# A change to a kernel

A Trainium2 kernel in raw Bass. Each change is traced through the code before it is run; then its result is given, and at the end why.

## The inputs

From the reference program:

~~~python
kernel_name = 'mk_prb_d2_jaxref_r8_8b8ce5'
~~~

The reference program's inputs, by name, type and shape:

~~~text
L0_attn_x: float32 [8, 512, 128]
L0_attn_w_qkv: float32 [384, 128]
L0_attn_b_qkv: float32 [384]
L0_attn_w_out: float32 [128, 128]
L0_attn_b_out: float32 [128]
L0_ffn_Ws1: float32 [128, 64]
L0_ffn_Ws2: float32 [64, 128]
L0_ffn_W1: float32 [8, 128, 64]
L0_ffn_W2: float32 [8, 64, 128]
L0_ffn_Wr: float32 [128, 8]
L1_attn_w_in: float32 [384, 128]
L1_attn_w_out: float32 [128, 128]
L1_attn_beta: float32 [16, 11]
L1_ffn_gamma_light: float32 [128]
L1_ffn_wq_light: float32 [128, 512]
L1_ffn_wkv_light: float32 [128, 1024]
L1_ffn_wo_light: float32 [512, 128]
L1_ffn_q_routing_token: float32 [128]
L1_ffn_kv_routing_token: float32 [128]
L1_ffn_gamma_heavy: float32 [128]
L1_ffn_wq_heavy: float32 [128, 512]
L1_ffn_wkv_heavy: float32 [1024, 128]
L1_ffn_wo_heavy: float32 [512, 128]
~~~

## The kernel

This version passes the check below. Parts that the changes do not touch are left out, as marked.

~~~python
import math
from contextlib import ExitStack
import concourse.bass as bass
from concourse import mybir
from concourse.alu_op_type import AluOpType as ALU
ACT = mybir.ActivationFunctionType
F32 = mybir.dt.float32
BF16 = mybir.dt.bfloat16
I32 = mybir.dt.int32
AX = mybir.AxisListType
P = 128
B, S, D = 8, 512, 128
T = S // P
H0, HD0 = 16, 8
NEG = -1e30
# ... lines 16 to 21 left out
class Chain:
    def __init__(self, eng, sem, turn=0, per=0):
        self.eng, self.sem, self.base, self.per, self.n = eng, sem, turn * per, per, 0
    def __call__(self, ins, held=None):
        self.n += 1
        ins.then_inc(self.sem, 1)
        self.eng.wait_ge(self.sem, self.base + self.n)
# ... lines 29 to 36 left out
    for _ in range(2):
# ... lines 38 to 40 left out
class Mem:
    def __init__(self, nc, ctx, phase=""):
        self.nc, self.ctx, self.phase, self.sems = nc, ctx, phase, []
    def sb(self, name, shape, dt=F32):
        return self.ctx.enter_context(self.nc.sbuf_tensor(self.phase + name, shape, dt))
    def sem(self, name):
        sem = self.ctx.enter_context(self.nc.semaphore(self.phase + name))
        self.sems.append(sem.num)
        return sem
LATE_LOADS = 11
BETA_FACTOR = (1.0, 1.0, 1.0, 4.0, 1.0, 4.0, 1.0, 4.0, 1.0, 8.0, 2.0)
# ... lines 52 to 175 stand in the diff
    return max(value, 1) if isinstance(value, int) else value
def pipelined(eng, turn, plan):
    for i in range(-2, B):
        turn(i, plan(i >= 0, -1 <= i < B - 1, i < B - 2, i), i % 2)
MAX_UNITS = [(3, (h,)) for h in range(4)] + [(2, (h,)) for h in range(4)] + [(1, (0, 1)), (1, (2, 3)), (0, (0, 1, 2, 3))]
GROUPS = H0 // 4
N_MAX = GROUPS * len(MAX_UNITS)
EXP_UNITS = ([[(h, 0, 0)] for h in range(4)] + [[(h, 1, 0), (h, 3, 3 * P)] for h in range(4)]
             + [[(h, 2, 0), (h + 1, 2, 2 * P)] for h in (0, 2)])
N_GRP = len(EXP_UNITS)
N_EXP = GROUPS * N_GRP
SLOTS = 3
PT_SLOTS = 8
QUAD_ENDS = (3, 7, 9)
QUADS = len(QUAD_ENDS)
N_PV = GROUPS * QUADS
# ... lines 192 to 201 stand in the diff
        return 1 if idx[0] < N_MAX // 2 else 0
    if name in ("parts", "minus_max"):
        return 1 if idx[0] < GROUPS // 2 else 0
    return AHEAD[name]
def l0_plan(p2, p1, front, i=None):
# ... lines 207 to 212 stand in the diff
    step = (end - first) / N_MAX
    for half, wanted in ((1, p2), (0, p1)):
        for k in range(N_MAX // 2) if wanted else ():
            put(first + (k + (1 - half) * N_MAX // 2) * step, "max", half * N_MAX // 2 + k)
# ... lines 217 to 228 left out
    if p2:
        first, end = L0_AT["scores"]
# ... lines 231 to 239 left out
def layer0(nc, g, w):
    with ExitStack() as ctx:
        m = Mem(nc, ctx, "l0_")
        ps = g.ps
# ... lines 244 to 251 left out
        qS, kS = g.qS, g.kS
# ... lines 253 to 260 left out
        mpart_full = m.sb("mpart", [P, T, P], BF16)
        mpart = mpart_full[:, :, 0:12].rearrange("p t (c h) -> p t c h", c=3)
        mT = m.sb("mT", [12, S], BF16)
        PT = m.sb("PT", [P, PT_SLOTS, S])
# ... lines 265 to 268 left out
        (xn_made, turned, xnT_made, qk_proj, full_made, rest_made, second_made, split, stored, laid, laid_late,
         v_proj, v_made, h_proj, relu, squared, l_proj, l_made, scored, maxed, m_made, m_turned, mT_made, mlaid,
         st_made, exped, pv_done, OT_made, OT_turned, o_made, o_turned, oT_made, acc_made, x_made, x_bias, xnT_kept) = loop_sems = tuple(
            m.sem(n) for n in (
# ... lines 273 to 275 left out
        rows_set, rows_laid, v_set, m_clear, bq_made, dch_pre, dch_post, held = (
            m.sem(n) for n in "rows_set rows_laid v_set m_clear bq_made dch_pre dch_post held".split())
        BANK_M, BANK_S, BANK_O = 7, 2, 5
        BANKS_MAX = (0, 1, 6)
        by_feature = nc.dram_tensor("by_feature", [2, 3, P, S], BF16).ap()
        LOADS = 2 * len(Q_PART) + 1
# ... lines 282 to 302 stand in the diff
                        sp.wait_ge(split, upto(b, 2, n + 1))
                        sp.wait_ge(laid, upto(b, 16 * LOADS, 0))
                        sp.wait_ge(laid_late, upto(b, 16 * LOADS, 0))
                        sp.dma_start(by_feature[n].rearrange("c p s -> p c s"), part[:, n, :, :]).then_inc(stored, 16)
                    elif name == "lay_out":
# ... lines 308 to 311 left out
                        sp.dma_start(qS[a][ROW_MAX:ROW_MAX + 3, half, :], none[:].to_broadcast([3, H0 // 2, S])).then_inc(landed, 16)
                        for rows, side, parts in ((qS[a], 0, Q_PART), (kS[a], 1, K_PART)):
                            for r, c in enumerate(parts):
                                sp.dma_start(rows[HD0 * r:HD0 * r + HD0, half, :],
                                             by_feature[side, c].rearrange("(h d) s -> d h s", d=HD0)[:, half, :]).then_inc(landed, 16)
            pipelined(sp, turn, l0_plan)
# ... lines 318 to 335 stand in the diff
                    n = idx[0] if idx else 0
                    if name == "hidden":
                        pool.wait_ge(relu, upto(b, 1, 1))
                        pool.wait_ge(acc_made, upto(b - 1, 1, 0))
                        pool.tensor_tensor(h2[1 - a][:], hr[:], hr[:], ALU.mult).then_inc(squared, 1)
# ... lines 341 to 345 left out
                    elif name == "turn":
                        pool.wait_ge(xnT_made, upto(b, 1, 1))
                        pool.sem_inc(held, 1)
                        pool.tensor_copy(g.xnT_all[:, bass.ds(b * S, S)], xnT[:]).then_inc(xnT_kept, 1)
# ... lines 350 to 356 stand in the diff
                    name, *idx = [step for step in l0_plan(i > 0, i >= 0, i < B - 1) if step[0] in EMPTIED][-1]
                    before.append((name, i - 1 + ahead(name, idx), idx[0] if idx else 0))
                for name, *idx in plan:
                    b = i + ahead(name, idx)
                    n = idx[0] if idx else 0
                    if name in EMPTIED:
                        for last, of, k in before:
                            sem, per = EMPTIED[last]
                            pe.wait_ge(sem, upto(of, per, k + 1))
                        before = [(name, b, n)]
                    if name == "turn":
                        pe.wait_ge(xn_made, upto(b, 1, 1))
# ... lines 369 to 376 stand in the diff
                            ins = pe.matmul(ps[:, BANK_M, t * P:(t + 1) * P], lhsT=xnT[:, t * P:(t + 1) * P], rhs=g.wt[:, 2, :],
# ... lines 378 to 383 stand in the diff
                            ins = pe.matmul(ps[:, BANK_M, t * 8:(t + 1) * 8], lhsT=xnT[:, t * P:(t + 1) * P], rhs=g.wr[:],
                                            start=True, stop=True)
                        ins.then_inc(l_proj, 1)
                    elif name == "max":
# ... lines 388 to 393 stand in the diff
                        if n == N_MAX // 2:
                            pe.wait_ge(laid_late, upto(b, 16 * LOADS, 16 * LOADS))
                        pe.wait_ge(maxed, upto(b, N_MAX, n - 2))
                        bank = BANKS_MAX[(b * N_MAX + n) % 3]
                        q, k = qS[b % 2], kS[b % 2]
# ... lines 399 to 425 left out
                    elif name == "weigh":
                        grp, quad = divmod(n, QUADS)
# ... lines 428 to 433 left out
                        first = grp * N_GRP + (QUAD_ENDS[quad - 1] + 1 if quad else 0)
                        parts = [(kt, hh, u, c) for u in range(first, end + 1) for hh, kt, c in EXP_UNITS[u % N_GRP]]
# ... lines 436 to 449 left out
                    elif name == "out_project":
                        pe.wait_ge(oT_made, upto(b, 1, 1))
                        pe.wait_ge(squared, upto(b, 1, 1))
                        for t in range(T):
                            out = ps[:, BANK_M, t * P:(t + 1) * P]
                            pe.matmul(out, lhsT=oT[:, t * P:(t + 1) * P], rhs=g.wt[:, 3, :], start=True, stop=False)
                            ins = pe.matmul(out, lhsT=h2[a][:, t * P:(t + 1) * P], rhs=g.ws2[:], start=False, stop=True)
                        ins.then_inc(acc_made, 1)
# ... lines 458 to 463 stand in the diff
                for name, *idx in plan:
                    b = i + ahead(name, idx)
                    n = idx[0] if idx else 0
                    if name == "turn":
                        act.wait_ge(turned, upto(b, 1, 1))
                        act.wait_ge(l_proj, upto(b, 1, 0))
                        act.wait_ge(xnT_kept, upto(b, 1, 0))
                        act.copy(xnT[:], ps[:, BANK_M, :]).then_inc(xnT_made, 1)
# ... lines 472 to 478 left out
                    elif name == "split" and idx[1] == 0:
                        act.wait_ge(rest_made, upto(b, 2, n + 1))
                        act.copy(part[:, n, 1, :], rest[:]).then_inc(second_made, 1)
# ... lines 482 to 485 left out
                    elif name == "minus_max":
                        act.wait_ge(m_turned, upto(b, GROUPS, n + 1))
                        act.wait_ge(mlaid, upto(b, 16 * GROUPS, 16 * n))
                        act.copy(mT[:], ps[:, BANK_M, :].bitcast(BF16)[0:12, 0:S]).then_inc(mT_made, 1)
                    elif name == "scores":
                        act.wait_ge(st_made, upto(b, N_EXP, n + 1))
                        act.wait_ge(pv_done, upto(b, N_PV, quad_of(n - PT_SLOTS) + 1))
                        act.activation(PT[:, n % PT_SLOTS, :], ps[:, BANK_S + n % SLOTS, :], ACT.Exp).then_inc(exped, 1)
                    elif name == "weigh" and n % QUADS == QUADS - 1:
# ... lines 495 to 497 left out
                        act.copy(OT[:], ps[:, BANK_O, :]).then_inc(OT_made, 1)
                    elif name == "out_turn":
                        act.wait_ge(o_turned, upto(b, 1, 1))
                        act.wait_ge(acc_made, upto(b, 1, 0))
                        act.copy(oT[:], ps[:, BANK_M, :]).then_inc(oT_made, 1)
# ... lines 503 to 508 stand in the diff
                for name, *idx in plan:
# ... lines 510 to 517 stand in the diff
                        for t in range(T):
# ... lines 519 to 524 stand in the diff
                        dve.wait_ge(turned, upto(b, 1, 0))
                        for t in range(T):
                            ins = dve.tensor_scalar(xn[:, t, :], g.xs[:, bass.ds(b * T + t, 1), :], mv[:, t, 0:1],
                                                    rstd[:, 1, t:t + 1], ALU.subtract, ALU.mult)
                        ins.then_inc(xn_made, 1)
                    elif name == "split" and idx[1] == 0:
                        dve.wait_ge(full_made, upto(b, 2, n + 1))
                        dve.wait_ge(split, upto(b, 2, n))
                        dve.tensor_tensor(rest[:], full[:], part[:, n, 0, :], ALU.subtract).then_inc(rest_made, 1)
                    elif name == "split":
# ... lines 535 to 541 stand in the diff
                            ins = dve.tensor_tensor(va[1 - a][:, t, :, 0:HD0],
                                                    ps[:, BANK_M, t * P:(t + 1) * P].rearrange("p (h d) -> p h d", h=H0),
                                                    g.bv[:].rearrange("p (h d) -> p h d", h=H0), ALU.add)
                        ins.then_inc(v_made, 1)
                    elif name == "logits":
# ... lines 547 to 549 left out
                    elif name == "max":
                        grp, u = divmod(n, len(MAX_UNITS))
                        qt, heads = MAX_UNITS[u]
# ... lines 553 to 575 left out
                    elif name == "out_project":
                        dve.wait_ge(acc_made, upto(b, 1, 1))
                        dve.wait_ge(x_bias, upto(b, 1, 1))
                        x_b = g.xs[:, bass.ds(b * T, T), :]
                        dve.tensor_tensor(x_b, ps[:, BANK_M, :].rearrange("p (t d) -> p t d", t=T), x_b,
# ... lines 581 to 586 stand in the diff
        m = Mem(nc, ctx, "gt_")
        top = m.sb("top8", [P, N, 8])
        d = m.sb("gate_d", [P, 4, N])
        total = m.sb("gate_total", [P, 1])
        topped, exped, dch, counted, summed, flagged = (m.sem(n) for n in "topped exped dch counted summed flagged".split())
        block = ctx.enter_context(nc.Block())
        @block.vector
        def _(dve):
            link = Chain(dve, dch)
            for t in range(N):
                ins = dve.max(top[:, t, :], g.logits[:, t, :])
            link(ins)
            dve.tensor_tensor(d[:, 0, :], top[:, :, 1], top[:, :, 0], ALU.subtract).then_inc(topped, 1)
            dve.wait_ge(exped, 1)
            link(dve.tensor_scalar(d[:, 2, :], d[:, 1, :], 1.0, None, ALU.add))
            link(dve.reciprocal(d[:, 3, :], d[:, 2, :]))
            link(dve.tensor_scalar(d[:, 3, :], d[:, 3, :], 1.0, None, ALU.is_ge))
            link(dve.tensor_tensor(g.gate[:], g.logits[:], top[:, :, 0:1].to_broadcast([P, N, 8]), ALU.is_equal))
            link(dve.tensor_tensor(g.gate[:], g.gate[:],
                                   d[:, 3, :].rearrange("p (n a) -> p n a", a=1).to_broadcast([P, N, 8]), ALU.mult))
            dve.tensor_reduce(total[:], g.gate[:], AX.XY, ALU.add).then_inc(counted, 1)
            dve.wait_ge(summed, 1)
            dve.tensor_copy(g.any_gate[:], g.ps[:, 0, 0:1]).then_inc(flagged, 1)
            dve.wait_ge(flagged, 1)
        @block.scalar
        def _(act):
            act.wait_ge(topped, 1)
            act.activation(d[:, 1, :], d[:, 0, :], ACT.Exp).then_inc(exped, 1)
        @block.sync
        def _(sp):
            sp.wait_ge(g.late_loaded, 16 * LATE_LOADS)
        @block.gpsimd
        def _(pool):
            pool.sem_clear(g.spent_sems)
        @block.tensor
        def _(pe):
            pe.wait_ge(counted, 1)
            pe.matmul(g.ps[:, 0, 0:1], lhsT=g.ones[:], rhs=total[:], start=True, stop=True).then_inc(summed, 1)
def routed_experts(nc, g):
    with ExitStack() as ctx:
        m = Mem(nc, ctx, "ex_")
        ps = g.ps
# ... lines 629 to 636 left out
        block = ctx.enter_context(nc.Block())
        @block.sync
        def _(sp):
            for turns in (added, g_turned, gated, squared, y_made):
                sp.sem_inc(turns, 1)
        @block.gpsimd
        def _(pool):
            with pool.If(pool.value_load(g.any_gate[0:1, 0:1]) > 0):
                pool.memset(esel[:], 1.0).then_inc(e_set, 1)
                pool.wait_ge(e_set, 1)
                pool.affine_select(out=esel[:], in_=esel[:], compare_op=ALU.is_equal, fill=0.0, base=0,
                                   pattern=[[-2, 4], [-1, 2], [0, 64]], channel_multiplier=1).then_inc(e_set, 1)
        @block.tensor
        def _(pe):
            with pe.If(pe.value_load(g.any_gate[0:1, 0:1]) > 0):
                pe.wait_ge(e_set, 2)
                with pe.Fori(0, B) as i:
                    pe.wait_ge(gate_copied, i + 1)
                    for t in range(T):
                        ins = pe.transpose(ps[0:8, 0, t * P:(t + 1) * P], gate[:, t, :], g.ident[:])
                    ins.then_inc(g_turned, 1)
                    pe.wait_ge(gT_made, i + 1)
                    for c in range(4):
                        pe.wait_ge(squared, i * 4 + c + 1)
                        pe.matmul(ps[:, 1 + c % 2, :], lhsT=g.w1[:, 2 * c:2 * c + 2, :],
                                  rhs=g.xnT_all[:, bass.ds(i * S, S)], start=True, stop=True).then_inc(h_made, 1)
                        pe.wait_ge(gated, i * 4 + c + 1)
                        pe.matmul(ps[:, 3 + c % 2, :], lhsT=esel[:, c, :, :], rhs=gT[:], start=True,
                                  stop=True).then_inc(spread, 1)
                    pe.wait_ge(gated, i * 4 + 4 + 1)
                    pe.wait_ge(added, i + 1)
                    for t in range(T):
                        for c in range(4):
                            ins = pe.matmul(ps[:, 5, t * P:(t + 1) * P], lhsT=r2[:, c, t * P:(t + 1) * P], rhs=g.w2[:, c, :],
                                            start=c == 0, stop=c == 3)
                    ins.then_inc(y_made, 1)
        @block.scalar
        def _(act):
            with act.If(act.value_load(g.any_gate[0:1, 0:1]) > 0):
                with act.Fori(0, B) as i:
                    act.wait_ge(g_turned, i + 2)
                    act.copy(gT[:], ps[0:8, 0, :]).then_inc(gT_made, 1)
                    for c in range(4):
                        act.wait_ge(h_made, i * 4 + c + 1)
                        act.wait_ge(gated, i * 4 + 1)
                        act.activation(r[:, c, :], ps[:, 1 + c % 2, :], ACT.Relu).then_inc(relu_made, 1)
        @block.vector
        def _(dve):
            with dve.If(dve.value_load(g.any_gate[0:1, 0:1]) > 0):
                with dve.Fori(0, B) as i:
                    dve.wait_ge(g_turned, i + 1)
                    dve.tensor_copy(gate[:], g.gate[:, bass.ds(i * T, T), :]).then_inc(gate_copied, 1)
                    dve.wait_ge(y_made, i + 1)
                    for c in range(4):
                        dve.wait_ge(relu_made, i * 4 + c + 1)
                        dve.tensor_tensor(r2[:, c, :], r[:, c, :], r[:, c, :], ALU.mult).then_inc(squared, 1)
                        dve.wait_ge(spread, i * 4 + c + 1)
                        dve.wait_ge(squared, i * 4 + c + 2)
                        dve.tensor_tensor(r2[:, c, :], r2[:, c, :], ps[:, 3 + c % 2, :], ALU.mult).then_inc(gated, 1)
                    dve.wait_ge(y_made, i + 2)
                    x_b = g.xs[:, bass.ds(i * T, T), :]
                    dve.tensor_tensor(x_b, ps[:, 5, :].rearrange("p (t d) -> p t d", t=T), x_b, ALU.add).then_inc(added, 1)
                dve.wait_ge(added, B + 1)
KEEP = (256, 128)
# ... lines 701 to 705 left out
ROUTES = 2 * B
# ... lines 707 to 709 left out
PICKED = {B - 4: 9, B - 3: 9, B - 2: 10, B - 1: PICKS - 28}
CUT_TURNS = B - 4
def routing_slots(i):
# ... lines 713 to 722 left out
    else:
        first = sum(count for turn, count in PICKED.items() if turn < i)
# ... lines 725 to 778 left out
def layer1(nc, g):
    HL, HDL = 8, 64
    with ExitStack() as ctx:
        m = Mem(nc, ctx, "l1_")
        ps = g.ps
# ... lines 784 to 804 left out
        PT = m.sb("PT", [P, 2, S])
# ... lines 806 to 818 left out
        var, rstd, norm, fine, tmp = (ob[:, 2, k * B * T:(k + 1) * B * T] for k in range(5))
# ... lines 820 to 846 left out
        DONE = {"turn_xn": xn_turned, "turn_xr": xr_turned, "cheb_k": k_proj, "cheb_q": q_proj, "cheb_v": v_proj,
                "local_q": lq_proj, "local_k": lk_proj, "local_v": lv_proj, "sum_keys": kv_prod, "cheb_out": c_out,
                "cheb_project": c_proj}
        EMPTIED = {"turn_xn": (xnT_made, 1), "turn_xr": (xlT_made, 1), "cheb_k": (raw_made, 2), "cheb_q": (raw_made, 2),
# ... lines 851 to 864 left out
        block = ctx.enter_context(nc.Block())
# ... lines 866 to 876 left out
        def _(sp):
            for sem in loop_sems:
                sp.sem_inc(sem, PRIME)
            for b in range(B):
                sp.wait_ge(s_out, b + 1)
                sp.dma_start(g.s_dram[:, b, :], s_rows[b]).then_inc(s_stored, 16)
            def turn(i, plan, a):
                for name, n in plan:
                    if name == "fetch":
                        sp.wait_ge(s_stored, 16 * B)
                        sp.dma_start(s[:], g.s_dram.rearrange("r b (e n) -> (r b e) n", e=8)).then_inc(s_loaded, 16)
                    elif name == "score":
                        sp.wait_ge(score_made, 1)
                        sp.dma_start(g.sc_dram.rearrange("r (e n) -> (r e) n", e=8), E[:]).then_inc(score_out, 16)
                        sp.wait_ge(score_out, 16)
                        sp.dma_start(sc[:], g.sc_dram).then_inc(score_in, 16)
            pipelined(sp, turn, l1_plan)
        @block.gpsimd
        def _(pool):
            pool.memset(tk[:, 0, :, :], 1.0).then_inc(ones_set, 1)
            pool.memset(tq[:, 0, :], 1.0).then_inc(ones_set, 1)
            for a in range(2):
                pool.memset(lv[a][:], 1.0).then_inc(ones_set, 1)
            pool.memset(minus[:], -ROOT2).then_inc(ones_set, 1)
# ... lines 901 to 1144 left out
        def _(dve):
# ... lines 1146 to 1173 left out
            def turn(i, plan, a):
                nxt = 1 - a
                link = chains.setdefault(i < 0, Chain(dve, dch_pre if i < 0 else dch_post))
                for name, n in plan:
# ... lines 1178 to 1322 left out
                    elif name == "pick":
# ... lines 1324 to 1326 left out
                        rows = slice(0, ROUTES) if n < KEEP[1] // 8 else slice(0, B)
# ... lines 1328 to 1353 left out
def heavy(nc, g, out):
    HL, HDL = 8, 64
    NK, NQ = KEEP
    KT = NK // P
    with ExitStack() as ctx:
        m = Mem(nc, ctx, "hv_")
        ps = g.ps
# ... lines 1361 to 1370 left out
        PT = m.sb("PT", [P, 2, KT, S])
# ... lines 1372 to 1384 left out
        DONE = {"gather": (gathered, xg_made, 1), "turn_xg": (xg_turned, xgT_made, 1), "turn_pick": (pick_turned, pickT_made, 1),
                "kept_q": (q_proj, q_made, 1), "kept_k": (k_proj, k_made, 2), "kept_v": (v_proj, v_made, 2),
                "scatter": (scattered, x_made, 1)}
        block = ctx.enter_context(nc.Block())
# ... lines 1389 to 1391 left out
        def _(sp):
            for sem in loop_sems:
                sp.sem_inc(sem, PRIME)
            def turn(i, plan, a):
                for name, n in plan:
                    b = batch_of(i, name)
                    if name == "scatter":
                        sp.wait_ge(x_made, upto(b, 1, 1))
                        sp.dma_start(out[bass.ds(b, 1)].rearrange("b (t p) d -> p (b t) d", p=P),
                                     g.xs[:, bass.ds(b * T, T), :]).then_inc(stored, 16)
            pipelined(sp, turn, heavy_plan)
            sp.wait_ge(stored, 16 * B)
        @block.gpsimd
        def _(pool):
            for a in range(2):
                pool.memset(v[a][:], 1.0).then_inc(ones_set, 1)
        @block.tensor
        def _(pe):
            def turn(i, plan, a):
                last = {} if i < 0 else {BANK["scatter", 0]: ("scatter", 0, i - 1)}
                for name, n in plan:
                    b = batch_of(i, name)
                    if name in DONE:
                        bank = BANK[name, n]
                        if bank in last:
                            of, k_last, b_last = last[bank]
                            _, emptied, per = DONE[of]
# ... lines 1419 to 1439 left out
                    elif name == "kept_k":
                        for c in range(2):
                            first = (2 * n + c) * P
# ... lines 1443 to 1453 left out
                    if name == "scores":
# ... lines 1455 to 1458 left out
                        rows = slice(64 * n, 64 * n + 64)
# ... lines 1460 to 1495 left out
        def _(act):
            def turn(i, plan, a):
                nxt = 1 - a
                for name, n in plan:
                    b = batch_of(i, name)
                    if name in ("gather", "turn_xg", "kept_q", "kept_k"):
                        done, _, per = DONE[name]
# ... lines 1503 to 1532 left out
        def _(dve):
            dve.wait_ge(ones_set, 2)
            chains = {}
            def turn(i, plan, a):
# ... lines 1537 to 1585 left out
class Shared:
    def __init__(self, nc, ctx):
        m = Mem(nc, ctx)
        self.ps = ctx.enter_context(nc.psum_tensor("ps", [P, 8, 512], F32))
        self.xs = m.sb("xs", [P, B * T, P])
        self.ident = m.sb("ident", [P, P])
        self.identb = m.sb("identb", [P, P], BF16)
        self.maskb = m.sb("maskb", [P, 2, P], BF16)
        self.ones = m.sb("ones", [P, P])
        self.blk = m.sb("blk", [P, P])
        self.iota = m.sb("iota", [P, 256])
        self.mbeta = m.sb("mbeta", [P, 11, 32])
        self.wt = m.sb("wt", [P, 7, P])
        self.wout4 = m.sb("wout4", [P, 4, P])
        self.wkh, self.wvh = m.sb("wkh", [P, 512]), m.sb("wvh", [P, 512])
        self.ws1, self.ws2, self.wr = m.sb("ws1", [P, P]), m.sb("ws2", [P, P]), m.sb("wr", [P, 8])
        self.w1, self.w2 = m.sb("w1", [P, 8, 64]), m.sb("w2", [P, 4, P])
        self.bqkv, self.bv, self.bo = m.sb("bqkv", [P, 3]), m.sb("bv", [P, P]), m.sb("bo", [P, P])
        self.gl, self.gh, self.tok = m.sb("gl", [P, 1]), m.sb("gh", [P, 1]), m.sb("tok", [P, 2])
        self.wql, self.wkvl, self.wol = m.sb("wql", [P, 512]), m.sb("wkvl", [P, 1024]), m.sb("wol", [P, 4, P])
        self.wqh, self.woh = m.sb("wqh", [P, 512]), m.sb("woh", [P, 4, P])
        self.logits = m.sb("logits", [P, B * T, 8])
# ... lines 1608 to 1610 left out
        self.spent_sems = range(0)
        self.x_loaded, self.late_loaded = m.sem("x_loaded"), m.sem("late_loaded")
# ... lines 1613 to 1617 left out
def build(nc, w, out):
    with ExitStack() as ctx:
        g = Shared(nc, ctx)
        with ExitStack() as first:
# ... lines 1622 to 1628 stand in the diff
        layer1(nc, g)
        heavy(nc, g, out)
_INS = ['L0_attn_x', 'L0_attn_w_qkv', 'L0_attn_b_qkv', 'L0_attn_w_out', 'L0_attn_b_out', 'L0_ffn_Ws1', 'L0_ffn_Ws2',
        'L0_ffn_W1', 'L0_ffn_W2', 'L0_ffn_Wr', 'L1_attn_w_in', 'L1_attn_w_out', 'L1_attn_beta', 'L1_ffn_gamma_light',
        'L1_ffn_wq_light', 'L1_ffn_wkv_light', 'L1_ffn_wo_light', 'L1_ffn_q_routing_token',
# ... lines 1634 to 1648 left out
~~~

## The check

Each version is built for the chip and then run in the instruction-level simulator with its race detector on. The run must end, and the outputs must be finite and agree with the reference within bounds. A version can fail by a data race, a semaphore race, a deadlock, NaN or inf, wrong values, a read of memory that it has not written, or a refusal by the build. The simulator fills memory that was never written with NaN and refuses most reads of bytes that still belong to an earlier tile.

## Change 1, to the kernel above

~~~diff
--- before.py
+++ after.py
@@ -52,124 +52,6 @@
 ROOT2 = 2.0 ** 0.5
 SQUARES = ((2, 1, ROOT2, 0.0), (4, 2, ROOT2, -ROOT2), (6, 3, 2.0 * ROOT2, 0.0), (8, 4, ROOT2, -ROOT2))
 PRODUCTS = ((3, 2, -1.5, 1), (5, 2, -1.0, 3), (7, 4, -1.0, 3), (9, 6, -1.0, 3), (10, 4, -1.0, 6))
-def setup(nc, g, w):
-    with ExitStack() as ctx:
-        m = Mem(nc, ctx)
-        nat = m.sb("nat", [P, 16, P])
-        loaded, w_loaded, ident_made, ident_b, turned, moved, made, beta_ld, mb, rows_clear, rep_made, padded = (m.sem(n) for n in (
-            "loaded", "w_loaded", "ident_made", "ident_b", "turned", "moved", "made", "beta_ld", "mb", "rows_clear", "rep_made", "padded"))
-        g.spent_sems = range(min(m.sems), max(m.sems) + 1)
-        rep = m.sb("rep", [P, 4, 4, 32])
-        betac = m.sb("betac", [P, 11])
-        blk4 = m.sb("blk4", [P, 32])
-        block = ctx.enter_context(nc.Block())
-        ps = g.ps
-        @block.sync
-        def _(sp):
-            with nc.allow_non_contiguous_dma(reason="columns of small vectors"):
-                sp.dma_start(nat[:, 0:3, :], w["L0_attn_w_qkv"].rearrange("(c p) d -> p c d", p=P)).then_inc(w_loaded, 16)
-                sp.dma_start(nat[:, 3, :], w["L0_attn_w_out"]).then_inc(w_loaded, 16)
-                sp.dma_start(nat[:, 4:7, :], w["L1_attn_w_in"].rearrange("(c p) d -> p c d", p=P)).then_inc(w_loaded, 16)
-                sp.dma_start(nat[:, 7, :], w["L1_attn_w_out"]).then_inc(w_loaded, 16)
-                sp.dma_start(nat[:, 8:16, :], w["L1_ffn_wkv_heavy"].rearrange("(c p) d -> p c d", p=P)).then_inc(w_loaded, 16)
-                n = 0
-                x = w["L0_attn_x"].rearrange("b (t p) d -> p (b t) d", p=P)
-                for dst, src in (
-                    (g.xs[:, 0:2 * T, :], x[:, 0:2 * T, :]),
-                    (g.ws1[:, 0:64], w["L0_ffn_Ws1"]), (g.ws2[0:64, :], w["L0_ffn_Ws2"]), (g.wr[:], w["L0_ffn_Wr"]),
-                    (g.bqkv[:], w["L0_attn_b_qkv"].rearrange("(c p) -> p c", p=P)),
-                    (g.bv[:], w["L0_attn_b_qkv"][2 * P:3 * P].rearrange("(a d) -> a d", a=1).to_broadcast([P, P])),
-                    (g.bo[:], w["L0_attn_b_out"].rearrange("(a d) -> a d", a=1).to_broadcast([P, P])),
-                ):
-                    sp.dma_start(dst, src).then_inc(loaded, 16)
-                    n += 1
-                sp.dma_start(betac[:], w["L1_attn_beta"].rearrange("h (a m) -> h a m", a=1)
-                             .to_broadcast([H0, HD0, 11])).then_inc(beta_ld, 16)
-            sp.wait_ge(loaded, 16 * n)
-        @block.scalar
-        def _(act):
-            with nc.allow_non_contiguous_dma(reason="columns of small vectors"):
-                x = w["L0_attn_x"].rearrange("b (t p) d -> p (b t) d", p=P)
-                act.dma_start(g.xs[:, 2 * T:B * T, :], x[:, 2 * T:B * T, :]).then_inc(g.x_loaded, 16)
-                for dst, src in (
-                    (g.w1[:], w["L0_ffn_W1"].rearrange("e d f -> d e f")),
-                    (g.w2[:], w["L0_ffn_W2"].rearrange("(c e) f d -> (e f) c d", e=2)),
-                    (g.gl[:], w["L1_ffn_gamma_light"].rearrange("(p a) -> p a", a=1)),
-                    (g.gh[:], w["L1_ffn_gamma_heavy"].rearrange("(p a) -> p a", a=1)),
-                    (g.tok[:, 0:1], w["L1_ffn_kv_routing_token"].rearrange("(p a) -> p a", a=1)),
-                    (g.tok[:, 1:2], w["L1_ffn_q_routing_token"].rearrange("(p a) -> p a", a=1)),
-                    (g.wql[:], w["L1_ffn_wq_light"]), (g.wkvl[:], w["L1_ffn_wkv_light"]),
-                    (g.wol[:], w["L1_ffn_wo_light"].rearrange("(c p) d -> p c d", p=P)),
-                    (g.wqh[:], w["L1_ffn_wq_heavy"]),
-                    (g.woh[:], w["L1_ffn_wo_heavy"].rearrange("(c p) d -> p c d", p=P)),
-                ):
-                    act.dma_start(dst, src).then_inc(g.late_loaded, 16)
-        @block.gpsimd
-        def _(pool):
-            pool.memset(g.ident[:], 1.0).then_inc(made, 1)
-            pool.memset(g.maskb[:], 0.0).then_inc(made, 1)
-            pool.memset(g.ones[:], 1.0).then_inc(made, 1)
-            pool.memset(g.blk[:], 1.0).then_inc(made, 1)
-            pool.wait_ge(made, 4)
-            pool.affine_select(out=g.ident[:], in_=g.ident[:], compare_op=ALU.is_equal, fill=0.0, base=0,
-                               pattern=[[-1, P]], channel_multiplier=1).then_inc(ident_made, 1)
-            pool.affine_select(out=g.maskb[:, 0, :], in_=g.maskb[:, 0, :], compare_op=ALU.is_ge, fill=NEG, base=0,
-                               pattern=[[-1, P]], channel_multiplier=1).then_inc(made, 1)
-            pool.affine_select(out=g.maskb[:, 1, :], in_=g.maskb[:, 1, :], compare_op=ALU.is_ge, fill=NEG, base=0,
-                               pattern=[[1, P]], channel_multiplier=-1).then_inc(made, 1)
-            pool.affine_select(out=g.blk[:], in_=g.blk[:], compare_op=ALU.is_ge, fill=0.0, base=0,
-                               pattern=[[-HD0, H0], [0, HD0]], channel_multiplier=1).then_inc(made, 1)
-            pool.wait_ge(made, 7)
-            pool.affine_select(out=g.blk[:], in_=g.blk[:], compare_op=ALU.is_ge, fill=0.0, base=HD0 - 1,
-                               pattern=[[HD0, H0], [0, HD0]], channel_multiplier=-1).then_inc(made, 1)
-            pool.iota(g.iota[:], pattern=[[1, 256]], base=0, channel_multiplier=0,
-                      allow_small_or_imprecise_dtypes=True).then_inc(made, 1)
-            pool.wait_ge(ident_made, 1)
-            pool.tensor_copy(g.identb[:], g.ident[:]).then_inc(ident_b, 1)
-            for rows in (g.kS[1], g.qS[1]):
-                pool.memset(rows[:].bitcast(F32), 0.0).then_inc(rows_clear, 1)
-            pool.memset(g.ws1[:, 64:P], 0.0).then_inc(padded, 1)
-            pool.wait_ge(padded, 1)
-            pool.memset(g.ws2[64:P, :], 0.0).then_inc(padded, 1)
-            pool.wait_ge(padded, 2)
-            pool.wait_ge(made, 9)
-            pool.wait_ge(ident_b, 1)
-            pool.wait_ge(rows_clear, 4)
-        @block.tensor
-        def _(pe):
-            pe.wait_ge(ident_made, 1)
-            pe.wait_ge(w_loaded, 80)
-            for c in [*range(7), *range(8, 16)]:
-                pe.transpose(ps[:, c // 4, (c % 4) * P:(c % 4 + 1) * P], nat[:, c, :], g.ident[:])
-            pe.wait_ge(rep_made, 1)
-            for r in range(4):
-                ins = pe.transpose(ps[:, 4, r * P:(r + 1) * P], rep[:, r, :, :], g.ident[:])
-            ins.then_inc(turned, 1)
-        @block.vector
-        def _(dve):
-            for rows in (g.qS[0], g.kS[0]):
-                dve.memset(rows[:].bitcast(F32), 0.0).then_inc(rows_clear, 1)
-            dve.wait_ge(w_loaded, 80)
-            dve.tensor_copy(rep[:], nat[:, 7, :].rearrange("p (r a d) -> p r a d", r=4, a=1).to_broadcast([P, 4, 4, 32])).then_inc(rep_made, 1)
-            dve.wait_ge(turned, 1)
-            dve.tensor_copy(g.wt[:, 0:4, :], ps[:, 0, :]).then_inc(moved, 1)
-            dve.tensor_copy(g.wt[:, 4:7, :], ps[:, 1, 0:3 * P]).then_inc(moved, 1)
-            dve.tensor_copy(g.wout4[:], ps[:, 4, :].rearrange("p (r d) -> p r d", r=4)).then_inc(moved, 1)
-            for c in (0, 1):
-                heads = ps[:, 2 + c, :].rearrange("p (h k d) -> p h k d", h=4, k=2)
-                for k, dst in ((0, g.wkh), (1, g.wvh)):
-                    dve.tensor_copy(dst[:, c * 256:c * 256 + 256].rearrange("p (h d) -> p h d", h=4),
-                                    heads[:, :, k, :]).then_inc(moved, 1)
-            dve.wait_ge(made, 9)
-            dve.wait_ge(beta_ld, 16)
-            for first in range(0, P, 32):
-                quad = slice(first, first + 32)
-                dve.tensor_copy(blk4[quad, :], g.blk[quad, quad]).then_inc(mb, 1)
-            dve.wait_ge(mb, 4)
-            for k in range(11):
-                dve.tensor_scalar(g.mbeta[:, k, :], blk4[:], betac[:, k:k + 1], BETA_FACTOR[k], ALU.mult, ALU.mult).then_inc(mb, 1)
-            dve.wait_ge(mb, 15)
-            dve.wait_ge(moved, 7)
 PRIME = 3
 def upto(b, per, n):
     value = b * per + n + PRIME
@@ -192,10 +74,10 @@
 def quad_of(u):
     grp, u = divmod(u, N_GRP)
     return grp * QUADS + next(q for q, end in enumerate(QUAD_ENDS) if u <= end)
-L0_AT = {"v": 1, "hidden": 3, "logits": 4.8, "max": (2.5, 46), "parts": 0.3, "minus_max": 2.92, "norm": (0.5, 2.5, 3.5, 4.6), "turn": 8.9,
+L0_AT = {"later_weights": 24, "v": 1, "hidden": 3, "logits": 4.8, "max": (2.5, 46), "parts": 0.3, "minus_max": 2.92, "norm": (0.5, 2.5, 3.5, 4.6), "turn": 8.9,
          "lay_out": (26, 40.8), "project": (11.01, 18.9), "split": (1.54, 5), "weigh": 2.01, "scores": (-0.2, 40.5), "turn_out": 3.3,
          "out_turn": 46.1, "out_project": 48}
-AHEAD = {"v": 1, "hidden": 1, "logits": 1, "norm": 2, "turn": 2, "project": 2, "split": 2, "lay_out": 2,
+AHEAD = {"later_weights": 0, "later_loads": 0, "v": 1, "hidden": 1, "logits": 1, "norm": 2, "turn": 2, "project": 2, "split": 2, "lay_out": 2,
          "scores": 0, "weigh": 0, "turn_out": 0, "out_turn": 0, "out_project": 0}
 def ahead(name, idx):
     if name == "max":
@@ -207,6 +89,10 @@
     at = {}
     def put(u, *step):
         at.setdefault(u, []).append(step)
+    if p1 and not p2:
+        put(L0_AT["later_weights"], "later_weights")
+    if i == 0:
+        put(0, "later_loads")
     if p1:
         put(L0_AT["v"], "v"), put(L0_AT["hidden"], "hidden"), put(L0_AT["logits"], "logits")
     first, end = L0_AT["max"]
@@ -282,21 +168,65 @@
         EMPTIED = {"v": (v_made, 1), "hidden": (relu, 1), "logits": (l_made, 1), "minus_max": (mT_made, GROUPS),
                    "turn": (xnT_made, 1), "project": (full_made, 2), "turn_out": (o_made, GROUPS),
                    "out_turn": (oT_made, 1), "out_project": (x_made, 1)}
-        g.spent_sems = range(g.spent_sems.start, max(m.sems) + 1)
+        betac = m.sb("betac", [P, 11])
+        blk4 = m.sb("blk4", [P, 32])
+        nat = PT[:, 0:4, :].rearrange("p a (c d) -> p (a c) d", d=P)
+        rep = PT[:, 4, :].rearrange("p (r a d) -> p r a d", r=4, a=4)
+        (x0_loaded, x1_loaded, wqkv_loaded, first_loaded, w_loaded, beta_ld, ident_made, ident_b, made, rows_clear, padded,
+         wqkv_turned, wqkv_made, rep_made, w_turned, moved, mb) = (m.sem(n) for n in (
+             "x0_loaded x1_loaded wqkv_loaded first_loaded w_loaded beta_ld ident_made ident_b made rows_clear padded "
+             "wqkv_turned wqkv_made rep_made w_turned moved mb").split())
+        FIRST_LOADS = 7
+        g.spent_sems = range(min(m.sems), max(m.sems) + 1)
         block = ctx.enter_context(nc.Block())
         @block.sync
         def _(sp):
+            x = w["L0_attn_x"].rearrange("b (t p) d -> p (b t) d", p=P)
+            sp.dma_start(g.xs[:, 0:T, :], x[:, 0:T, :]).then_inc(x0_loaded, 16)
+            sp.dma_start(nat[:, 0:3, :], w["L0_attn_w_qkv"].rearrange("(c p) d -> p c d", p=P)).then_inc(wqkv_loaded, 16)
             for sem in loop_sems:
                 sp.sem_inc(sem, PRIME)
+            with nc.allow_non_contiguous_dma(reason="columns of small vectors"):
+                for dst, src in (
+                    (g.bqkv[:], w["L0_attn_b_qkv"].rearrange("(c p) -> p c", p=P)),
+                    (g.bv[:], w["L0_attn_b_qkv"][2 * P:3 * P].rearrange("(a d) -> a d", a=1).to_broadcast([P, P])),
+                    (g.bo[:], w["L0_attn_b_out"].rearrange("(a d) -> a d", a=1).to_broadcast([P, P])),
+                    (g.ws1[:, 0:64], w["L0_ffn_Ws1"]), (g.ws2[0:64, :], w["L0_ffn_Ws2"]), (g.wr[:], w["L0_ffn_Wr"]),
+                    (nat[:, 3, :], w["L0_attn_w_out"]),
+                ):
+                    sp.dma_start(dst, src).then_inc(first_loaded, 16)
+                sp.dma_start(g.xs[:, T:2 * T, :], x[:, T:2 * T, :]).then_inc(x1_loaded, 16)
+                sp.dma_start(betac[:], w["L1_attn_beta"].rearrange("h (a m) -> h a m", a=1)
+                             .to_broadcast([H0, HD0, 11])).then_inc(beta_ld, 16)
+            sp.dma_start(nat[:, 4:7, :], w["L1_attn_w_in"].rearrange("(c p) d -> p c d", p=P)).then_inc(w_loaded, 16)
+            sp.dma_start(nat[:, 7, :], w["L1_attn_w_out"]).then_inc(w_loaded, 16)
+            sp.dma_start(nat[:, 8:16, :], w["L1_ffn_wkv_heavy"].rearrange("(c p) d -> p c d", p=P)).then_inc(w_loaded, 16)
+            sp.dma_start(g.xs[:, 2 * T:B * T, :], x[:, 2 * T:B * T, :]).then_inc(g.x_loaded, 16)
             sp.wait_ge(rows_set, 4)
             for a in range(2):
+                sp.wait_ge(rows_clear, 2 * a + 2)
                 for rows, r, kind in [(kS[a], ROW_POS, 0), (qS[a], ROW_POS, 1)] + [(kS[a], ROW_MAX + c, 2) for c in range(3)]:
                     sp.dma_start(rows[r:r + 1, :, :], fixed[:, kind:kind + 1, :].to_broadcast([1, H0, S])).then_inc(rows_laid, 16)
             def turn(i, plan, a):
                 for name, *idx in plan:
                     b = i + ahead(name, idx)
                     n = idx[0] if idx else 0
-                    if name == "minus_max":
+                    if name == "later_loads":
+                        with nc.allow_non_contiguous_dma(reason="columns of small vectors"):
+                            for dst, src in (
+                                (g.w1[:], w["L0_ffn_W1"].rearrange("e d f -> d e f")),
+                                (g.w2[:], w["L0_ffn_W2"].rearrange("(c e) f d -> (e f) c d", e=2)),
+                                (g.gl[:], w["L1_ffn_gamma_light"].rearrange("(p a) -> p a", a=1)),
+                                (g.gh[:], w["L1_ffn_gamma_heavy"].rearrange("(p a) -> p a", a=1)),
+                                (g.tok[:, 0:1], w["L1_ffn_kv_routing_token"].rearrange("(p a) -> p a", a=1)),
+                                (g.tok[:, 1:2], w["L1_ffn_q_routing_token"].rearrange("(p a) -> p a", a=1)),
+                                (g.wql[:], w["L1_ffn_wq_light"]), (g.wkvl[:], w["L1_ffn_wkv_light"]),
+                                (g.wol[:], w["L1_ffn_wo_light"].rearrange("(c p) d -> p c d", p=P)),
+                                (g.wqh[:], w["L1_ffn_wq_heavy"]),
+                                (g.woh[:], w["L1_ffn_wo_heavy"].rearrange("(c p) d -> p c d", p=P)),
+                            ):
+                                sp.dma_start(dst, src).then_inc(g.late_loaded, 16)
+                    elif name == "minus_max":
                         sp.wait_ge(mT_made, upto(b, GROUPS, n + 1))
                         sp.dma_start(qS[b % 2][ROW_MAX:ROW_MAX + 3, 4 * n:4 * n + 4, :], mT[:]).then_inc(mlaid, 16)
                     elif name == "split" and idx[1] == 1:
@@ -318,18 +248,45 @@
             sp.wait_ge(mlaid, upto(B, 16 * GROUPS, 0))
         @block.gpsimd
         def _(pool):
+            pool.memset(g.ident[:], 1.0).then_inc(made, 1)
+            pool.memset(g.maskb[:], 0.0).then_inc(made, 1)
+            pool.memset(g.ones[:], 1.0).then_inc(made, 1)
+            pool.memset(g.blk[:], 1.0).then_inc(made, 1)
+            pool.wait_ge(made, 4)
+            pool.affine_select(out=g.ident[:], in_=g.ident[:], compare_op=ALU.is_equal, fill=0.0, base=0,
+                               pattern=[[-1, P]], channel_multiplier=1).then_inc(ident_made, 1)
             pool.iota(fixed[:, 0, :], pattern=[[1, S]], base=-S // 2, channel_multiplier=0,
                       allow_small_or_imprecise_dtypes=True).then_inc(rows_set, 1)
             pool.memset(fixed[:, 1, :], 1.0).then_inc(rows_set, 1)
             pool.memset(fixed[:, 2, :], -1.0).then_inc(rows_set, 1)
             pool.memset(none[:], 0.0).then_inc(rows_set, 1)
-            pool.memset(mpart_full[:].bitcast(F32), 0.0).then_inc(m_clear, 1)
-            pool.wait_ge(m_clear, 1)
+            pool.memset(kS[0][:].bitcast(F32), 0.0).then_inc(rows_clear, 1)
             for a in range(2):
                 pool.memset(va[a][:, :, :, HD0:32], 0.0).then_inc(v_set, 1)
+            pool.memset(mpart_full[:].bitcast(F32), 0.0).then_inc(m_clear, 1)
+            pool.memset(g.ws1[:, 64:P], 0.0).then_inc(padded, 1)
+            pool.wait_ge(padded, 1)
+            pool.memset(g.ws2[64:P, :], 0.0).then_inc(padded, 1)
+            pool.wait_ge(padded, 2)
             pool.wait_ge(v_set, 2)
             for a in range(2):
                 pool.memset(va[a][:, :, :, HD0:HD0 + 1], 1.0).then_inc(v_set, 1)
+            pool.affine_select(out=g.maskb[:, 0, :], in_=g.maskb[:, 0, :], compare_op=ALU.is_ge, fill=NEG, base=0,
+                               pattern=[[-1, P]], channel_multiplier=1).then_inc(made, 1)
+            pool.affine_select(out=g.maskb[:, 1, :], in_=g.maskb[:, 1, :], compare_op=ALU.is_ge, fill=NEG, base=0,
+                               pattern=[[1, P]], channel_multiplier=-1).then_inc(made, 1)
+            pool.affine_select(out=g.blk[:], in_=g.blk[:], compare_op=ALU.is_ge, fill=0.0, base=0,
+                               pattern=[[-HD0, H0], [0, HD0]], channel_multiplier=1).then_inc(made, 1)
+            pool.wait_ge(made, 7)
+            pool.affine_select(out=g.blk[:], in_=g.blk[:], compare_op=ALU.is_ge, fill=0.0, base=HD0 - 1,
+                               pattern=[[HD0, H0], [0, HD0]], channel_multiplier=-1).then_inc(made, 1)
+            pool.iota(g.iota[:], pattern=[[1, 256]], base=0, channel_multiplier=0,
+                      allow_small_or_imprecise_dtypes=True).then_inc(made, 1)
+            pool.wait_ge(ident_made, 1)
+            pool.tensor_copy(g.identb[:], g.ident[:]).then_inc(ident_b, 1)
+            for rows in (kS[1], qS[1]):
+                pool.memset(rows[:].bitcast(F32), 0.0).then_inc(rows_clear, 1)
+            pool.wait_ge(first_loaded, 16 * FIRST_LOADS)
             def turn(i, plan, a):
                 for name, *idx in plan:
                     b = i + ahead(name, idx)
@@ -350,7 +307,11 @@
             pipelined(pool, turn, l0_plan)
         @block.tensor
         def _(pe):
-            pe.wait_ge(v_set, 4)
+            pe.wait_ge(ident_made, 1)
+            pe.wait_ge(wqkv_loaded, 16)
+            for c in range(3):
+                ins = pe.transpose(ps[:, 0, c * P:(c + 1) * P], nat[:, c, :], g.ident[:])
+            ins.then_inc(wqkv_turned, 1)
             def turn(i, plan, a):
                 before = []
                 if i > -2:
@@ -369,8 +330,19 @@
                         for t in range(T):
                             ins = pe.transpose(ps[:, BANK_M, t * P:(t + 1) * P], xn[:, t, :], g.ident[:])
                         ins.then_inc(turned, 1)
+                    elif name == "later_weights":
+                        pe.wait_ge(wqkv_made, 1)
+                        pe.wait_ge(w_loaded, 48)
+                        for c in [3, 4, 5, 6, *range(8, 16)]:
+                            pe.transpose(ps[:, c // 4, (c % 4) * P:(c % 4 + 1) * P], nat[:, c, :], g.ident[:])
+                        pe.wait_ge(rep_made, 1)
+                        for r in range(4):
+                            ins = pe.transpose(ps[:, 4, r * P:(r + 1) * P], rep[:, r, :, :], g.ident[:])
+                        ins.then_inc(w_turned, 1)
                     elif name == "project":
                         pe.wait_ge(xnT_made, upto(b, 1, 1))
+                        if b == 0 and n == 0:
+                            pe.wait_ge(wqkv_made, 1)
                         pe.matmul(ps[:, BANK_M, :], lhsT=g.wt[:, n, :], rhs=xnT[:], start=True, stop=True).then_inc(qk_proj, 1)
                     elif name == "v":
                         for t in range(T):
@@ -378,6 +350,9 @@
                                             start=True, stop=True)
                         ins.then_inc(v_proj, 1)
                     elif name == "hidden":
+                        if b == 0:
+                            pe.wait_ge(first_loaded, 16 * FIRST_LOADS)
+                            pe.wait_ge(padded, 2)
                         pe.matmul(ps[:, BANK_M, :], lhsT=g.ws1[:], rhs=xnT[:], start=True, stop=True).then_inc(h_proj, 1)
                     elif name == "logits":
                         for t in range(T):
@@ -388,6 +363,10 @@
                         grp, u = divmod(n, len(MAX_UNITS))
                         qt, heads = MAX_UNITS[u]
                         N = (qt + 1) * P
+                        if b == 0 and n == 0:
+                            pe.wait_ge(moved, 7)
+                            pe.wait_ge(made, 9)
+                            pe.wait_ge(ident_b, 1)
                         if n == 0:
                             pe.wait_ge(rows_laid, 16 * 10)
                             pe.wait_ge(laid, upto(b, 16 * LOADS, 16 * LOADS))
@@ -458,6 +437,9 @@
             pipelined(pe, turn, l0_plan)
         @block.scalar
         def _(act):
+            act.wait_ge(wqkv_turned, 1)
+            act.copy(g.wt[:, 0:3, :], ps[:, 0, 0:3 * P]).then_inc(wqkv_made, 1)
+            act.wait_ge(first_loaded, 16 * FIRST_LOADS)
             act.mul(bq[:], g.bqkv[:, 0:1], HD0 ** -0.5).then_inc(bq_made, 1)
             act.wait_ge(bq_made, 1)
             def turn(i, plan, a):
@@ -503,6 +485,7 @@
             pipelined(act, turn, l0_plan)
         @block.vector
         def _(dve):
+            dve.memset(qS[0][:].bitcast(F32), 0.0).then_inc(rows_clear, 1)
             chains = {}
             def turn(i, plan, a):
                 link = chains.setdefault(i < 0, Chain(dve, dch_pre if i < 0 else dch_post))
@@ -510,8 +493,8 @@
                     b = i + ahead(name, idx)
                     n = idx[0] if idx else 0
                     if name == "norm" and n == 0:
-                        if b == 2:
-                            dve.wait_ge(g.x_loaded, 16)
+                        if b < 3:
+                            dve.wait_ge((x0_loaded, x1_loaded, g.x_loaded)[b], 16)
                         for t in range(T):
                             ins = dve.bn_stats(st[:, t, :], g.xs[:, bass.ds(b * T + t, 1), :])
                         link(ins, held)
@@ -519,6 +502,27 @@
                             ins = dve.bn_aggr(mv[:, t, :], st[:, t, :])
                         link(ins)
                         link(dve.tensor_scalar(rstd[:, 0, :], mv[:, :, 1], EPS, None, ALU.add))
+                    elif name == "later_weights":
+                        dve.wait_ge(w_loaded, 48)
+                        dve.tensor_copy(rep[:], nat[:, 7, :].rearrange("p (r a d) -> p r a d", r=4, a=1)
+                                        .to_broadcast([P, 4, 4, 32])).then_inc(rep_made, 1)
+                        dve.wait_ge(w_turned, 1)
+                        dve.tensor_copy(g.wt[:, 3, :], ps[:, 0, 3 * P:4 * P]).then_inc(moved, 1)
+                        dve.tensor_copy(g.wt[:, 4:7, :], ps[:, 1, 0:3 * P]).then_inc(moved, 1)
+                        dve.tensor_copy(g.wout4[:], ps[:, 4, :].rearrange("p (r d) -> p r d", r=4)).then_inc(moved, 1)
+                        for c in (0, 1):
+                            heads = ps[:, 2 + c, :].rearrange("p (h k d) -> p h k d", h=4, k=2)
+                            for k, dst in ((0, g.wkh), (1, g.wvh)):
+                                dve.tensor_copy(dst[:, c * 256:c * 256 + 256].rearrange("p (h d) -> p h d", h=4),
+                                                heads[:, :, k, :]).then_inc(moved, 1)
+                        dve.wait_ge(made, 9)
+                        dve.wait_ge(beta_ld, 16)
+                        for first in range(0, P, 32):
+                            quad = slice(first, first + 32)
+                            dve.tensor_copy(blk4[quad, :], g.blk[quad, quad]).then_inc(mb, 1)
+                        dve.wait_ge(mb, 4)
+                        for k in range(11):
+                            dve.tensor_scalar(g.mbeta[:, k, :], blk4[:], betac[:, k:k + 1], BETA_FACTOR[k], ALU.mult, ALU.mult).then_inc(mb, 1)
                     elif name == "norm" and n < 3:
                         inv_sqrt(dve, link, rstd[:, 0, :], rstd[:, 1, :], rstd[:, 2, :], n - 1)
                     elif name == "norm":
@@ -535,7 +539,9 @@
                         dve.wait_ge(second_made, upto(b, 2, n + 1))
                         dve.tensor_tensor(part[:, n, 2, :], rest[:], part[:, n, 1, :], ALU.subtract).then_inc(split, 1)
                     elif name == "v":
-                        dve.wait_ge(v_set, 4)
+                        if b == 0:
+                            dve.wait_ge(v_set, 4)
+                            dve.wait_ge(first_loaded, 16 * FIRST_LOADS)
                         dve.wait_ge(v_proj, upto(b, 1, 1))
                         dve.wait_ge(pv_done, upto(b - 1, N_PV, 0))
                         for t in range(T):
@@ -581,6 +587,7 @@
                                           ALU.add).then_inc(x_made, 1)
             pipelined(dve, turn, l0_plan)
             dve.wait_ge(x_made, upto(B, 1, 0))
+            dve.wait_ge(mb, 15)
 def gates(nc, g):
     N = B * T
     with ExitStack() as ctx:
@@ -1622,7 +1629,6 @@
             rows = Mem(nc, first, "l0_")
             g.qS = [rows.sb(f"qS{a}", [P, H0, S], BF16) for a in range(2)]
             g.kS = [rows.sb(f"kS{a}", [P, H0, S], BF16) for a in range(2)]
-            setup(nc, g, w)
             layer0(nc, g, w)
         gates(nc, g)
         routed_experts(nc, g)
~~~

### Trace

1. Hunks in order.
   - `setup` and its waits are removed, with private `nat` and `rep`.
   - `L0_AT`/`AHEAD` gain `later_weights` (24, ahead 0) and `later_loads`. `l0_plan` puts them when `p1 and not p2`, and when `i == 0`.
   - `layer0` gains `betac`, `blk4`, `nat` = PT slots 0..3, `rep` = PT slot 4, 17 semaphores and a new `spent_sems` range.
   - sp issues the loads and waits `rows_clear` at `2 * a + 2`; the late loads move into turn 0.
   - pool makes the constants, clears kS[0], kS[1], qS[1] and pads ws1/ws2.
   - PE does the wqkv transposes into bank 0, the later weights into banks 0..4, and has new waits in project, hidden and max.
   - ACT copies wt[0:3]. DVE clears qS[0], moves the later weights and builds mbeta, with a final `mb` wait.
   - `build` drops the call.

2. When does `later_weights` run? `pipelined` passes p2 = `i >= 0` and p1 = `-1 <= i < B - 1`, so only i = -1 has p1 without p2. N_MAX = 44 and step = (46 - 2.5)/44 = 0.989. The first max unit of b = 0 sits at 2.5 + 22*0.989 = 24.25, just after 24. Calls for `before` at i = 0 and i = -1 use (False, True, True) and (False, False, True); the name is not in EMPTIED, so the filter drops it.

3. Does `nat`/`rep` in PT meet the exponentials? PT holds 8 slots of 512 fp32. Slots 0..3 give 16 chunks of 128, and slot 4 gives 4*4*32 = 512. ACT writes PT only in "scores", in turns i >= 0, after `st_made`. PE produces scores after `pe.wait_ge(moved, 7)` at max b = 0, n = 0. `moved` follows `w_turned`, which follows the reads of `nat` and `rep`. The chain is whole.

4. Banks. The first transposes fill columns 0..383 of bank 0, and ACT reads them after `wqkv_turned`. PE returns to bank 0 at later_weights only after `wqkv_made`. DVE drains banks 0..4 with 1+1+1+4 = 7 increments of `moved`; PE touches none of them before its wait for 7. Other work of turn -1 before 24.25 uses bank 7. No collision there.

5. Loads. `first_loaded` has seven DMAs: bqkv, bv, bo, ws1, ws2, wr, nat[3]; 7*16 = 112 matches the waits. `w_loaded` has three, 48. PE reads nat[3] at 24 after `hidden` (3) waited 112. x0, x1 and the rest have one semaphore each, chosen by `(x0_loaded, x1_loaded, g.x_loaded)[b]`. betac waits for 16. Late loads still total 11 in `gates`. ACT waits 112 before bqkv, DVE waits before bv, pool waits before its turns. The pool bias add itself is left out.

6. Weights. Project b = 0, n = 0 runs in turn -2 and waits `wqkv_made`; v at turn -1 reads wt[2] later on the same queue. wt[3] is used in out_project, after `moved` 7. `act.copy(g.wt[:, 0:3, :], ps[:, 0, 0:3 * P])` gives [P,3,128] from [P,384], equal counts of fp32. The same differing ranks stand in the DVE copy of wt[4:7]; whether the ACT builder takes them is a small open risk.

7. `pool.wait_ge(m_clear, 1)` is gone; can DVE write mpart before its memset? The mpart memset stands before the two `HD0:HD0 + 1` memsets that bring `v_set` to 4. DVE waits `v_set` 4 at v, b = 0, position 1 of turn -1, before maxima at 24.25. The Trainium skill's GPSIMD Engine Reference says successive Pool instructions do not synchronise the cores, but core k serves its own partitions in order and an instruction completes only when all eight are done. Completion of the later memset therefore covers the earlier one.

8. Constants. PE waits `ident_made` before the first transpose. `made` counts 4 memsets, then 3 selects (7), then select and iota (9). All come from pool, and PE waits 9 and `ident_b` before the masks. `padded` 2 precedes hidden. `mb` is 4 + 11 = 15.

9. `rows_clear` now. Increments: pool kS[0], DVE qS[0], then pool kS[1] and pool qS[1]. The old code waited only for the total of 4. Now sp runs:
   `sp.wait_ge(rows_clear, 2 * a + 2)`
   For a = 0 the threshold is 2, and sp then writes ROW_POS of kS[0] and of qS[0] plus ROW_MAX rows of kS[0]. The intended pair is kS[0] and qS[0]. Can another pair give 2? Pool's kS[0] and kS[1] do.

10. Does anything hold pool's kS[1] memset until DVE's qS[0] memset is done, or until sp has passed its wait? Between them pool waits `padded` 2, `v_set` 2, `made` 7 and `ident_made` 1, all incremented by pool itself. None comes from DVE or sp; `first_loaded` comes after. So the value 2 can arrive with qS[0] still being zeroed, and sp's DMA of ones into qS[0] would be unordered with the memset. For a = 1 the threshold is 4, the total, which is sound, but it comes after the a = 0 DMAs.

11. Does any other wait cover it? `rows_set` 4 is pool only. Nothing before the a = 0 DMAs waits on DVE. By likely timing DVE's memset is its first instruction, while kS[1] is near the end of pool's prologue, so the intended pair normally wins. The ambiguity is in the counting rather than the values. Here no handshake holds the next increment until the earlier wait is met.

12. Deadlock. PE at 24 waits for `rep_made` from DVE at 24, whose earlier work needs PE steps before 24 only. sp's waits need pool and DVE prologues that depend on no turn. No cycle. `spent_sems` spans the layer's own semaphores, and each new one is waited on by some engine.

13. Weighing. Aliasing, banks, loads and weights close. The one fault is the threshold 2 on a semaphore raised by two unordered engines, which different increments can meet. It is met first, in sp's prologue. In the simulated timing the data would likely be right, so the forecast is a report on the semaphore, with a data race on qS[0] as its consequence; a pass remains possible if only the observed order counts.

Verdict before the run: it fails with a semaphore race (chance of passing: 27 in 100).

### Result

The version failed with a semaphore race.

~~~text
SemaphoreRace: Pool (I-547) increments semaphore 155:l0_rows_clear from 2 to 3 and is not ordered after SP (I-105)'s wait for it >= 2, which can be met by DVE (I-5782) (incremented it to 1) and also by this update: on hardware the wait may pass after either.
~~~

## Trying a fix

Steps 9 to 11 found this fault. SP (I-105) is `sp.wait_ge(rows_clear, 2 * a + 2)` at `a = 0`; DVE (I-5782) is the qS[0] memset; Pool (I-547), raising semaphore 155 from 2 to 3, is the kS[1] memset. That memset needs ordering after both slot-0 increments.

~~~diff
--- before.py
+++ after.py
@@ -285,4 +285,5 @@
             pool.wait_ge(ident_made, 1)
             pool.tensor_copy(g.identb[:], g.ident[:]).then_inc(ident_b, 1)
+            pool.wait_ge(rows_clear, 2)
             for rows in (kS[1], qS[1]):
                 pool.memset(rows[:].bitcast(F32), 0.0).then_inc(rows_clear, 1)
~~~

Before Pool's wait only the kS[0] and qS[0] memsets can raise `rows_clear`, so 2 means both finished. The kS[1] and qS[1] increments then follow everything that SP's first wait counted, and 4 remains the total. DVE's memset waits on nothing, so no cycle arises, and no semaphore or space is added. The remaining risk is a second fault behind this one, such as the dropped `m_clear` wait or a left-out line; a pass is more likely. Chance of passing: 77 in 100.

The patched version passed the check.

The run confirms that the race on `rows_clear` is gone and that the check finds no second fault behind it; the patched version was not run on a chip. It cures the fault: SP's wait for 2 can now be met by the slot-0 clears alone, and 4 stays the total. It gives up one overlap: Pool's last two clears can no longer start before DVE's `qS[0]` memset is done.

## Why change 1 failed

The rule behind the message: an increment that a wait for at least a count did not count, but by which the wait can also be met, must be ordered after that wait, or after the increments that the wait counted. The removed `setup` waited for the total, 4, where every increment is needed, so no order among the clears mattered.

By the code, a late DVE memset on a chip could overlap or erase the ones row that SP lays in `qS[0]`. That memset is DVE's first instruction, while `kS[1]` comes near the end of Pool's prologue, so the bad order looks unlikely; chip timing was not run.

The trace in hindsight. The forecast was right. Steps 9 and 10 decided it, and both hold. Recounted, `rows_clear` has 1 + 3 = 4 increments; `made` reaches 9, `moved` 7, `mb` 15, and the late loads number 11. The bias add in step 5 rested on left-out lines. The patched version keeps the ACT copy into `wt[:, 0:3, :]`, which settles the rank doubt of step 6 for the builder. It also leaves out the `m_clear` wait of step 7, and the check passes. The data race on `qS[0]` that step 13 names as a consequence was not reported; Pool's wait removes its cause as well.

To carry over. When a wait for a semaphore's full total is split into partial thresholds, list every engine that increments it and check whether a different subset of increments can reach each threshold. Where two unordered engines contribute and a different subset of increments can reach an intermediate value, that value does not say which writes are done, unless the later increments are held until the intended ones have arrived or the wait has passed.
